# A change to a kernel

A Trainium2 kernel in Tile for eight cores. Each change is traced through the code before it is run; then its result is given, and at the end why.

## The kernel

This version passes the check below.

~~~python
from concourse import mybir
F32 = mybir.dt.float32
BF16 = mybir.dt.bfloat16
F16 = mybir.dt.float16
ALU = mybir.AluOpType
ACT = mybir.ActivationFunctionType
AX = mybir.AxisListType
P = 128
N = 1024
KB = 8
D = 128
LAYERS = 2
OFF_TILE, OFF_NT = 112, 3
DIA_TILE, DIA_NT = 128, 4
def input_shard_spec():
    full = ("core_a", "core_b", "hbm")
    return {"x": (full, None, None), "adj": (full, None, None)}
class Ctx:
    pass
def block_shape(i, j):
    if i == j:
        return DIA_TILE, DIA_NT
    return OFF_TILE, OFF_NT
def col_base(i, j):
    if i == j:
        return (KB - 1) * OFF_NT
    jj = j if j < i else j - 1
    return jj * OFF_NT
NOFF = (KB - 1) * OFF_NT
NCOL = NOFF + DIA_NT
def setup(c, ins):
    nc = c.nc
    cp = c.const
    def row_bc(ap, width, name):
        t = cp.tile([P, width], F32, name=name)
        s = cp.tile([P, width], BF16, name=name + "_b")
        nc.scalar.dma_start(out=s[:], in_=ap.partition_broadcast(P))
        nc.vector.tensor_copy(t[:], s[:])
        return t
    def col(ap, name):
        s = cp.tile([P, 1], BF16, name=name + "_b")
        t = cp.tile([P, 1], F32, name=name)
        nc.scalar.dma_start(out=s[:], in_=ap.rearrange("(p o) -> p o", o=1))
        nc.vector.tensor_copy(t[:], s[:])
        return t
    ones_f = c.work.tile([P, P], F32, name="ones_f", tag="h2")
    nc.gpsimd.memset(ones_f[:], 1.0)
    idf = cp.tile([P, P], F32, name="idf")
    nc.gpsimd.affine_select(out=idf[:], in_=ones_f[:], pattern=[[-1, P]], compare_op=ALU.is_equal, fill=0.0, base=0, channel_multiplier=1)
    c.ident = cp.tile([P, P], BF16, name="ident")
    nc.vector.tensor_copy(c.ident[:], idf[:])
    c.identf = idf
    tri = c.work.tile([P, P], F32, name="tri", tag="y")
    nc.gpsimd.affine_select(out=tri[:], in_=ones_f[:], pattern=[[1, P]], compare_op=ALU.is_ge, fill=0.0, base=0, channel_multiplier=-1)
    c.tri_incl = cp.tile([P, P], BF16, name="tri_incl")
    nc.vector.tensor_copy(c.tri_incl[:], tri[:])
    c.tri_strict = cp.tile([P, P], BF16, name="tri_strict")
    nc.vector.tensor_tensor(c.tri_strict[:], tri[:], idf[:], op=ALU.subtract)
    it = c.work.tile([P, 512], mybir.dt.int32, name="it", tag="t0")
    nc.gpsimd.iota(it[:], pattern=[[1, 512]], base=1, channel_multiplier=0)
    c.iota_s = cp.tile([P, 512], F16, name="iota_s")
    nc.vector.tensor_copy(c.iota_s[:], it[:])
    c.iota_p = cp.tile([P, P], BF16, name="iota_p")
    nc.vector.tensor_copy(c.iota_p[:], it[:, :P])
    itc = cp.tile([P, 1], mybir.dt.int32, name="itc")
    nc.gpsimd.iota(itc[:], pattern=[[1, 1]], base=1, channel_multiplier=1)
    c.col_idx = cp.tile([P, 1], BF16, name="col_idx")
    nc.vector.tensor_copy(c.col_idx[:], itc[:])
    c.ones_row = cp.tile([1, P], BF16, name="ones_row")
    nc.vector.memset(c.ones_row[:], 1.0)
    c.ones_col = cp.tile([P, 1], BF16, name="ones_col")
    nc.vector.memset(c.ones_col[:], 1.0)
    c.neg_half = cp.tile([P, KB], F32, name="neg_half")
    nc.gpsimd.memset(c.neg_half[:], -0.5)
    def load(ap, shape, name):
        t = cp.tile(shape, BF16, name=name)
        nc.scalar.dma_start(out=t[:], in_=ap)
        return t
    def transposed(src, name):
        ps = c.psum.tile([P, P], BF16, name="tp_ps", tag="m")
        nc.tensor.transpose(ps[:], src, c.ident[:])
        t = cp.tile([P, P], BF16, name=name)
        nc.vector.tensor_copy(t[:], ps[:])
        return t
    w0 = load(ins["L0_gnn_W"][:, :], [P, 256], "w0")
    c.w0t = [transposed(w0[:, :P], "w0ta"), transposed(w0[:, P:], "w0tb")]
    c.b0 = load(ins["L0_gnn_b"][:].rearrange("(o d) -> o d", o=1), [1, P], "b0")
    w1 = load(ins["L1_gnn_W"][:, :], [P, P], "w1")
    c.w1t = transposed(w1[:], "w1t")
    c.b1 = row_bc(ins["L1_gnn_b"][:], P, "b1")
    c.we1a, c.we1b, c.be1, c.we2, c.hbe2, c.wu1, c.bu1, c.wu2, c.bu2, c.gamma, c.beta = ([] for _ in range(11))
    for l in range(LAYERS):
        c.we1a.append(load(ins["L2_gnn_We1"][l, :P, :], [P, P], f"we1a{l}"))
        c.we1b.append(load(ins["L2_gnn_We1"][l, P:, :], [P, P], f"we1b{l}"))
        c.be1.append(col(ins["L2_gnn_be1"][l, :], f"be1{l}"))
        c.we2.append(load(ins["L2_gnn_We2"][l, :, :], [P, 1], f"we2{l}"))
        be2 = cp.tile([P, 1], BF16, name=f"be2{l}_b")
        nc.scalar.dma_start(out=be2[:], in_=ins["L2_gnn_be2"][l, :].partition_broadcast(P))
        hb = cp.tile([P, 1], F32, name=f"hbe2{l}")
        nc.vector.tensor_scalar(hb[:], be2[:], 0.5, None, op0=ALU.mult)
        c.hbe2.append(hb)
        c.wu1.append([load(ins["L2_gnn_Wu1"][l, h * P:(h + 1) * P, :], [P, 256], f"wu1{l}{h}") for h in range(2)])
        c.bu1.append([col(ins["L2_gnn_bu1"][l, h * P:(h + 1) * P], f"bu1{l}{h}") for h in range(2)])
        c.wu2.append([load(ins["L2_gnn_Wu2"][l, h * P:(h + 1) * P, :], [P, P], f"wu2{l}{h}") for h in range(2)])
        c.bu2.append(load(ins["L2_gnn_bu2"][l, :].rearrange("(o d) -> o d", o=1), [1, P], f"bu2{l}"))
        c.gamma.append(row_bc(ins["L2_gnn_gamma"][l, :], P, f"gamma{l}"))
        c.beta.append(row_bc(ins["L2_gnn_beta"][l, :], P, f"beta{l}"))
    w3 = load(ins["L3_gnn_W"][:, :], [P, P], "w3")
    w3t = transposed(w3[:], "w3t")
    av = cp.tile([P, 2], BF16, name="av")
    nc.scalar.dma_start(out=av[:], in_=ins["L3_gnn_a"][:, :].rearrange("(t p) o -> p (t o)", p=P))
    ps = c.psum.tile([P, 2], F32, name="wa_ps", tag="m")
    nc.tensor.matmul(ps[:], w3t[:], av[:], start=True, stop=True)
    c.w3x = cp.tile([P, P + 1], BF16, name="w3x")
    nc.vector.tensor_copy(c.w3x[:, :P], w3[:])
    nc.vector.tensor_copy(c.w3x[:, P:P + 1], ps[:, 0:1])
    c.wa2 = cp.tile([P, P], BF16, name="wa2")
    nc.vector.tensor_copy(c.wa2[:], ps[:, 1:2].to_broadcast([P, P]))
def layernorm(c, y, tag):
    nc = c.nc
    st = c.small.tile([P, KB, 6], F32, name="bn_st", tag="bn_st")
    mv = c.small.tile([P, KB, 2], F32, name="bn_mv", tag="bn_mv")
    for k in range(KB):
        nc.vector.bn_stats(st[:, k, :], y[:, k, :])
        nc.vector.bn_aggr(mv[:, k, :], st[:, k, :])
    ve = c.small.tile([P, KB], F32, name="bn_ve", tag="bn_ve")
    nc.vector.tensor_scalar(ve[:], mv[:, :, 1], 1e-5, None, op0=ALU.add)
    rstd = c.small.tile([P, KB], F32, name="bn_rs", tag="bn_rs")
    nc.gpsimd.tensor_tensor(rstd[:], ve[:], c.neg_half[:], op=ALU.pow)
    return mv, rstd
def ln_relu(c, y, out_dtype, tag):
    nc = c.nc
    mv, rstd = layernorm(c, y, tag)
    h = c.work.tile([P, KB, D], out_dtype, name="h_" + tag, tag="h_" + ("f" if out_dtype == F32 else "b"))
    for k in range(KB):
        nc.vector.tensor_scalar(h[:, k, :], y[:, k, :], mv[:, k, 0:1], rstd[:, k:k + 1], op0=ALU.subtract, op1=ALU.mult)
    nc.vector.tensor_scalar(h[:], h[:], 0.0, None, op0=ALU.max)
    return h
def transpose_feat(c, h, name):
    nc = c.nc
    ps = c.psum.tile([P, N], BF16, name="tf_ps", tag="m")
    for k in range(KB):
        nc.tensor.transpose(ps[:, k * P:(k + 1) * P], h[:, k, :], c.ident[:])
    t = c.work.tile([P, N], BF16, name=name, tag="featT")
    nc.scalar.copy(t[:], ps[:])
    return t
def mm_featT(c, lhs, rhs, name):
    nc = c.nc
    out = c.work.tile([P, N], BF16, name=name, tag="aggT")
    for h in range(2):
        ps = c.psum.tile([P, 512], F32, name="agg_ps", tag="m")
        for k in range(KB):
            nc.tensor.matmul(ps[:], lhs[:, k, :], rhs[:, k, h * 512:(h + 1) * 512], start=(k == 0), stop=(k == KB - 1))
        nc.scalar.copy(out[:, h * 512:(h + 1) * 512], ps[:])
    return out
def build_strip(c, adj, mask, maskT, i):
    nc = c.nc
    s = Ctx()
    cnt_ps = c.psum.tile([P, KB], F32, name="cnt_ps", tag="s")
    for j in range(KB):
        nc.tensor.matmul(cnt_ps[:, j:j + 1], maskT[:, j, i * P:(i + 1) * P], c.ones_col[:], start=True, stop=True)
    cnt = c.small.tile([P, KB], BF16, name="cnt", tag="cnt")
    nc.vector.tensor_copy(cnt[:], cnt_ps[:])
    st_ps = c.psum.tile([P, KB], F32, name="st_ps", tag="s")
    nc.tensor.matmul(st_ps[:], c.tri_strict[:], cnt[:], start=True, stop=True)
    start = c.small.tile([P, KB], F32, name="start", tag="start")
    end = c.small.tile([P, KB], F32, name="end", tag="end")
    nc.vector.tensor_copy(start[:], st_ps[:])
    nc.vector.tensor_tensor(end[:], start[:], cnt[:], op=ALU.add)
    posm = c.work.tile([P, KB, P], F16, name="posm", tag="posm")
    for h in range(2):
        pos_ps = c.psum.tile([P, 4, P], F32, name="pos_ps", tag="m")
        for jj in range(4):
            j = h * 4 + jj
            nc.tensor.matmul(pos_ps[:, jj, :], maskT[:, j, i * P:(i + 1) * P], c.tri_incl[:], start=True, stop=True)
        for jj in range(4):
            j = h * 4 + jj
            nc.vector.scalar_tensor_tensor(posm[:, j, :], pos_ps[:, jj, :], start[:, j:j + 1], mask[:, j * P:(j + 1) * P], op0=ALU.add, op1=ALU.mult)
    total = NCAP[i][-1]
    s.pn = c.slots.tile([P, total], BF16, name="pn", tag="pn")
    s.pm = c.slots.tile([P, total], BF16, name="pm", tag="pm")
    idx_ps = c.psum.tile([P, 2, NCOL], F32, name="idx_ps", tag="s")
    for j in range(KB):
        st, nt = block_shape(i, j)
        cap = st * nt
        o = NCAP[i][j]
        gt = c.work.tile([P, cap], BF16, name="gt", tag="gt")
        nc.vector.tensor_scalar(gt[:], c.iota_s[:, :cap], start[:, j:j + 1], None, op0=ALU.is_gt)
        pn = s.pn[:, o:o + cap]
        nc.vector.scalar_tensor_tensor(pn, c.iota_s[:, :cap], end[:, j:j + 1], gt[:], op0=ALU.is_le, op1=ALU.mult)
        rt = c.psum.tile([P, cap], F32, name="rt", tag="z")
        nc.tensor.matmul(rt[:], posm[:, j, :], pn, start=True, stop=True)
        pm = s.pm[:, o:o + cap]
        nc.vector.tensor_tensor(pm, rt[:], c.iota_s[:, :cap], op=ALU.is_equal)
        cb = col_base(i, j)
        for t in range(nt):
            nc.tensor.matmul(idx_ps[:st, 0, cb + t:cb + t + 1], s.pn[:, o + t * st:o + (t + 1) * st], c.col_idx[:], start=True, stop=True)
            nc.tensor.matmul(idx_ps[:st, 1, cb + t:cb + t + 1], s.pm[:, o + t * st:o + (t + 1) * st], c.col_idx[:], start=True, stop=True)
    s.idx = c.idxp.tile([P, 2, NCOL], F32, name="idx", tag="idx")
    nc.vector.tensor_copy(s.idx[:OFF_TILE, :, :NOFF], idx_ps[:OFF_TILE, :, :NOFF])
    nc.vector.tensor_copy(s.idx[:, :, NOFF:], idx_ps[:, :, NOFF:])
    return s
def _ncap():
    out = []
    for i in range(KB):
        o, row = 0, []
        for j in range(KB):
            row.append(o)
            st, nt = block_shape(i, j)
            o += st * nt
        out.append(row + [o])
    return out
NCAP = _ncap()
def gnn_layer(c, l, x, xb, adjT, strips):
    nc = c.nc
    xT = transpose_feat(c, xb, "xT")
    ab = c.work.tile([P, 2, KB, D], BF16, name="ab", tag="ab")
    for q, w in enumerate((c.we1a[l], c.we1b[l])):
        for h in range(2):
            ps = c.psum.tile([P, 4, D], F32, name="ab_ps", tag="m")
            for kk in range(4):
                k = 4 * h + kk
                nc.tensor.matmul(ps[:, kk, :], xT[:, k * P:(k + 1) * P], w[:], start=True, stop=True)
            nc.scalar.copy(ab[:, q, 4 * h:4 * h + 4, :], ps[:])
    msgT = c.work.tile([P, N], BF16, name="msgT", tag="aggT")
    for i in range(KB):
        s = strips[i]
        sc = c.psum.tile([P, NCOL], F32, name="sc", tag="s")
        for j in range(KB):
            st, nt = block_shape(i, j)
            cap = st * nt
            o = NCAP[i][j]
            z = c.psum.tile([P, cap], F32, name="z", tag="z")
            nc.tensor.matmul(z[:], ab[:, 0, i, :], s.pn[:, o:o + cap], start=True, stop=False)
            nc.tensor.matmul(z[:], ab[:, 1, j, :], s.pm[:, o:o + cap], start=False, stop=True)
            zr = c.work.tile([P, cap], BF16, name="zr", tag="zr")
            nc.scalar.activation(zr[:], z[:], ACT.Relu, bias=c.be1[l][:], scale=1.0)
            cb = col_base(i, j)
            for t in range(nt):
                nc.tensor.matmul(sc[:st, cb + t:cb + t + 1], zr[:, t * st:(t + 1) * st], c.we2[l][:], start=True, stop=True)
        w = c.small.tile([P, NCOL], F32, name="w", tag="w")
        for pr, sl in ((OFF_TILE, slice(0, NOFF)), (P, slice(NOFF, NCOL))):
            nc.scalar.activation(w[:pr, sl], sc[:pr, sl], ACT.Tanh, bias=c.hbe2[l][:pr], scale=0.5)
            nc.vector.tensor_scalar(w[:pr, sl], w[:pr, sl], 0.5, 0.5, op0=ALU.mult, op1=ALU.add)
        ut = c.work.tile([P, KB, P], BF16, name="ut", tag="ut")
        for h in range(2):
            u = c.psum.tile([P, 4, P], F32, name="u", tag="u")
            for jj in range(4):
                j = 4 * h + jj
                st, nt = block_shape(i, j)
                cb = col_base(i, j)
                for t in range(nt):
                    q = cb + t
                    am = c.oneh.tile([P, P], BF16, name="am", tag="am")
                    nc.vector.tensor_scalar(am[:st, :], c.iota_p[:st, :], s.idx[:st, 1, q:q + 1], w[:st, q:q + 1], op0=ALU.is_equal, op1=ALU.mult)
                    an = c.oneh.tile([P, P], BF16, name="an", tag="an")
                    nc.gpsimd.tensor_scalar(an[:st, :], c.iota_p[:st, :], s.idx[:st, 0, q:q + 1], None, op0=ALU.is_equal)
                    nc.tensor.matmul(u[:, jj, :], am[:st, :], an[:st, :], start=(t == 0), stop=(t == nt - 1))
            nc.vector.tensor_tensor(ut[:, 4 * h:4 * h + 4, :], u[:], adjT[:, 4 * h:4 * h + 4, i * P:(i + 1) * P], op=ALU.mult)
        mp = c.psum.tile([P, P], F32, name="mp", tag="m")
        for j in range(KB):
            nc.tensor.matmul(mp[:], xb[:, j, :], ut[:, j, :], start=(j == 0), stop=(j == KB - 1))
        nc.scalar.copy(msgT[:, i * P:(i + 1) * P], mp[:])
    h2 = c.work.tile([P, 2, N], BF16, name="h2", tag="h2")
    for kt in range(2):
        for h in range(2):
            ps = c.psum.tile([P, 512], F32, name="h2_ps", tag="m")
            sl = slice(h * 512, (h + 1) * 512)
            nc.tensor.matmul(ps[:], c.wu1[l][0][:, kt * P:(kt + 1) * P], xT[:, sl], start=True, stop=False)
            nc.tensor.matmul(ps[:], c.wu1[l][1][:, kt * P:(kt + 1) * P], msgT[:, sl], start=False, stop=True)
            nc.scalar.activation(h2[:, kt, sl], ps[:], ACT.Relu, bias=c.bu1[l][kt][:], scale=1.0)
    y = c.work.tile([P, KB, D], F32, name="y", tag="y")
    for h in range(2):
        ps = c.psum.tile([P, 4, D], F32, name="y_ps", tag="m")
        for kk in range(4):
            k = 4 * h + kk
            for kt in range(2):
                nc.tensor.matmul(ps[:, kk, :], h2[:, kt, k * P:(k + 1) * P], c.wu2[l][kt][:], start=(kt == 0), stop=False)
            nc.tensor.matmul(ps[:, kk, :], c.ones_row[:], c.bu2[l][:], start=False, stop=True)
        nc.vector.tensor_tensor(y[:, 4 * h:4 * h + 4, :], ps[:], x[:, 4 * h:4 * h + 4, :], op=ALU.add)
    mv, rstd = layernorm(c, y, "l2")
    xn = c.work.tile([P, KB, D], F32, name="xn", tag="h_f")
    for k in range(KB):
        nc.vector.tensor_scalar(xn[:, k, :], y[:, k, :], mv[:, k, 0:1], rstd[:, k:k + 1], op0=ALU.subtract, op1=ALU.mult)
    g = c.gamma[l][:].unsqueeze(1).to_broadcast([P, KB, D])
    b = c.beta[l][:].unsqueeze(1).to_broadcast([P, KB, D])
    nc.gpsimd.tensor_tensor(xn[:], xn[:], g, op=ALU.mult)
    nc.gpsimd.tensor_tensor(xn[:], xn[:], b, op=ALU.add)
    return xn
def process_batch(c, ins, b):
    nc = c.nc
    xin = c.work.tile([P, KB, D], BF16, name="xin", tag="ob")
    nc.sync.dma_start(out=xin[:], in_=ins["x"][b].rearrange("(k p) d -> p k d", p=P))
    adj = c.adjp.tile([P, KB, N], BF16, name="adj", tag="adj")
    for k in range(KB):
        nc.sync.dma_start(out=adj[:, k, :], in_=ins["adj"][b, k * P:(k + 1) * P, :])
    x = c.resid.tile([P, KB, D], F32, name="x", tag="x")
    nc.vector.tensor_copy(x[:], xin[:])
    adjT = c.adjp.tile([P, KB, N], BF16, name="adjT", tag="adjT")
    for j in range(KB):
        ps = c.psum.tile([P, N], BF16, name="adjT_ps", tag="z")
        for k in range(KB):
            nc.tensor.transpose(ps[:, k * P:(k + 1) * P], adj[:, k, j * P:(j + 1) * P], c.ident[:])
        if j % 2:
            nc.vector.tensor_copy(adjT[:, j, :], ps[:])
        else:
            nc.scalar.copy(adjT[:, j, :], ps[:])
    deg_ps = c.psum.tile([P, KB], F32, name="deg_ps", tag="s")
    for k in range(KB):
        for j in range(KB):
            nc.tensor.matmul(deg_ps[:, k:k + 1], adjT[:, j, k * P:(k + 1) * P], c.ones_col[:], start=(j == 0), stop=(j == KB - 1))
    rdeg = c.resid.tile([P, KB], F32, name="rdeg", tag="rdeg")
    nc.vector.reciprocal(rdeg[:], deg_ps[:])
    maskT = c.maskp.tile([P, KB, N], BF16, name="maskT", tag="maskT")
    for j in range(KB):
        nc.vector.tensor_scalar(maskT[:, j, :], adjT[:, j, :], 0.0, None, op0=ALU.not_equal)
    strips = []
    for i in range(KB):
        mask = c.work.tile([P, N], BF16, name="mask", tag="mask")
        nc.vector.tensor_scalar(mask[:], adj[:, i, :], 0.0, None, op0=ALU.not_equal)
        strips.append(build_strip(c, adj, mask, maskT, i))
    h0 = ln_relu(c, x, BF16, "0")
    h0T = transpose_feat(c, h0, "h0T")
    snT = mm_featT(c, h0, adj, "snT")
    t0 = c.work.tile([P, KB, D], F32, name="t0", tag="t0")
    for h in range(2):
        pa = c.psum.tile([P, 4, D], F32, name="pa", tag="m")
        for kk in range(4):
            k = 4 * h + kk
            nc.tensor.matmul(pa[:, kk, :], h0T[:, k * P:(k + 1) * P], c.w0t[0][:], start=True, stop=False)
            nc.tensor.matmul(pa[:, kk, :], c.ones_row[:], c.b0[:], start=False, stop=True)
        nc.scalar.copy(t0[:, 4 * h:4 * h + 4, :], pa[:])
        pb = c.psum.tile([P, 4, D], F32, name="pb", tag="m")
        for kk in range(4):
            k = 4 * h + kk
            nc.tensor.matmul(pb[:, kk, :], snT[:, k * P:(k + 1) * P], c.w0t[1][:], start=True, stop=True)
        for kk in range(4):
            k = 4 * h + kk
            nc.vector.scalar_tensor_tensor(t0[:, k, :], pb[:, kk, :], rdeg[:, k:k + 1], t0[:, k, :], op0=ALU.mult, op1=ALU.add)
    nc.vector.scalar_tensor_tensor(x[:], t0[:], 0.0, x[:], op0=ALU.max, op1=ALU.add)
    h1 = ln_relu(c, x, BF16, "1")
    agT = mm_featT(c, h1, adjT, "agT")
    t1 = c.work.tile([P, KB, D], F32, name="t1", tag="t0")
    for h in range(2):
        pa = c.psum.tile([P, 4, D], F32, name="pa1", tag="m")
        for kk in range(4):
            k = 4 * h + kk
            nc.tensor.matmul(pa[:, kk, :], agT[:, k * P:(k + 1) * P], c.w1t[:], start=True, stop=True)
        for kk in range(4):
            k = 4 * h + kk
            nc.vector.scalar_tensor_tensor(t1[:, k, :], pa[:, kk, :], rdeg[:, k:k + 1], c.b1[:], op0=ALU.mult, op1=ALU.add)
    nc.vector.scalar_tensor_tensor(t1[:], t1[:], 0.01, t1[:], op0=ALU.mult, op1=ALU.max)
    nc.vector.tensor_tensor(x[:], x[:], t1[:], op=ALU.add)
    xg = ln_relu(c, x, F32, "2")
    for l in range(LAYERS):
        xgb = c.work.tile([P, KB, D], BF16, name="xgb", tag="h_b")
        nc.vector.tensor_copy(xgb[:], xg[:])
        xg = gnn_layer(c, l, xg, xgb, adjT, strips)
    nc.vector.tensor_tensor(x[:], x[:], xg[:], op=ALU.add)
    h3 = ln_relu(c, x, BF16, "3")
    h3T = transpose_feat(c, h3, "h3T")
    wh = c.work.tile([P, KB, D], BF16, name="wh", tag="wh")
    wh1 = c.small.tile([P, KB], F32, name="wh1", tag="wh1")
    for k in range(KB):
        ps = c.psum.tile([P, P + 1], F32, name="wh_ps", tag="m")
        nc.tensor.matmul(ps[:], h3T[:, k * P:(k + 1) * P], c.w3x[:], start=True, stop=True)
        nc.scalar.copy(wh[:, k, :], ps[:, :P])
        nc.vector.tensor_copy(wh1[:, k:k + 1], ps[:, P:P + 1])
    wh2 = c.work.tile([P, N], F32, name="wh2", tag="ab")
    for h in range(2):
        ps = c.psum.tile([P, 512], F32, name="wh2_ps", tag="m")
        nc.tensor.matmul(ps[:], c.wa2[:], h3T[:, h * 512:(h + 1) * 512], start=True, stop=True)
        nc.scalar.copy(wh2[:, h * 512:(h + 1) * 512], ps[:])
    ob = c.work.tile([P, KB, D], BF16, name="ob", tag="ob")
    t3 = c.work.tile([P, KB, D], F32, name="t3", tag="t0")
    for k in range(KB):
        dsl = slice(k * P, (k + 1) * P)
        e = c.work.tile([P, N], F32, name="e", tag="h2")
        mb = c.work.tile([P, N], BF16, name="mb", tag="ut")
        nc.vector.tensor_scalar(mb[:], adj[:, k, :], 0.0, -5e12, op0=ALU.is_le, op1=ALU.mult)
        nc.vector.scalar_tensor_tensor(e[:], wh2[:], wh1[:, k:k + 1], adj[:, k, :], op0=ALU.add, op1=ALU.mult)
        ad = c.l3.tile([P, P], F32, name="ad", tag="ad")
        nc.gpsimd.tensor_tensor(ad[:], adj[:, k, dsl], c.identf[:], op=ALU.add)
        nc.vector.scalar_tensor_tensor(e[:, dsl], wh2[:, dsl], wh1[:, k:k + 1], ad[:], op0=ALU.add, op1=ALU.mult)
        nc.vector.tensor_scalar(mb[:, dsl], ad[:], 0.0, -5e12, op0=ALU.is_le, op1=ALU.mult)
        mx = c.small.tile([P, 1], F32, name="mx", tag="mx")
        nc.vector.tensor_tensor_reduce(out=e[:], in0=e[:], in1=mb[:], scale=1.0, scalar=-3e38, op0=ALU.add, op1=ALU.max, accum_out=mx[:])
        nm = c.small.tile([P, 1], F32, name="nm", tag="nm")
        nc.vector.tensor_scalar(nm[:], mx[:], -1.0, None, op0=ALU.mult)
        nc.vector.scalar_tensor_tensor(nm[:], mx[:], -0.2, nm[:], op0=ALU.mult, op1=ALU.min)
        nc.vector.scalar_tensor_tensor(e[:], e[:], 0.2, e[:], op0=ALU.mult, op1=ALU.max)
        pr = c.work.tile([P, N], BF16, name="pr", tag="mask")
        rs = c.small.tile([P, 1], F32, name="rs", tag="rs")
        nc.scalar.activation(pr[:], e[:], ACT.Exp, bias=nm[:], scale=1.0, accum_out=rs[:])
        rr = c.small.tile([P, 1], F32, name="rr", tag="rr")
        nc.vector.reciprocal(rr[:], rs[:])
        ps = c.psum.tile([P, N], BF16, name="pT_ps", tag="z")
        for j in range(KB):
            nc.tensor.transpose(ps[:, j * P:(j + 1) * P], pr[:, j * P:(j + 1) * P], c.ident[:])
        pT = c.work.tile([P, N], BF16, name="pT", tag="posm")
        nc.scalar.copy(pT[:], ps[:])
        po = c.psum.tile([P, D], F32, name="po", tag="u")
        for j in range(KB):
            nc.tensor.matmul(po[:], pT[:, j * P:(j + 1) * P], wh[:, j, :], start=(j == 0), stop=(j == KB - 1))
        nc.vector.tensor_scalar(t3[:, k, :], po[:], rr[:], None, op0=ALU.mult)
    en = c.work.tile([P, KB, D], F32, name="en", tag="y")
    nc.vector.tensor_scalar(en[:], t3[:], 0.0, None, op0=ALU.min)
    nc.scalar.activation(en[:], en[:], ACT.Exp)
    nc.vector.scalar_tensor_tensor(t3[:], t3[:], 0.0, en[:], op0=ALU.max, op1=ALU.add)
    nc.vector.scalar_tensor_tensor(ob[:], t3[:], -1.0, x[:], op0=ALU.add, op1=ALU.add)
    return ob
def kernel(tc, ins, outs):
    nc = tc.nc
    c = Ctx()
    c.nc, c.tc = nc, tc
    out = outs[0]
    with (
        tc.sbuf_pool(name="const", bufs=1) as c.const,
        tc.sbuf_pool(name="resid", bufs=2) as c.resid,
        tc.sbuf_pool(name="adjp", bufs=1) as c.adjp,
        tc.sbuf_pool(name="maskp", bufs=1) as c.maskp,
        tc.sbuf_pool(name="slots", bufs=8) as c.slots,
        tc.sbuf_pool(name="idxp", bufs=16) as c.idxp,
        tc.sbuf_pool(name="work", bufs=1) as c.work,
        tc.sbuf_pool(name="oneh", bufs=6) as c.oneh,
        tc.sbuf_pool(name="l3", bufs=1) as c.l3,
        tc.sbuf_pool(name="small", bufs=3) as c.small,
        tc.psum_pool(name="psum", bufs=2) as c.psum,
    ):
        setup(c, ins)
        for b in range(2):
            ob = process_batch(c, ins, b)
            every = c.maskp.tile([P, 8, N], BF16, name="every", tag="maskT")
            with tc.collective(replica_groups=[list(range(8))], shared_outs=[every[:]], sems=1) as cc:
                (recv,) = cc.sems
                cc.remote_dma_broadcast_einops(every[:], ob[:].rearrange("p k d -> p (k d)"), remote_sem=recv, repeat="R p f -> S p R f")
                cc.wait_inc(recv, 16, acquire=[every[:]])
            for r in range(8):
                nc.sync.dma_start(
                    out=out[2 * r + b].rearrange("(k p) d -> p k d", p=P),
                    in_=every[:, r, :].rearrange("p (k d) -> p k d", d=D),
                )
~~~

## The check

Each version is built for the chip and then run in the instruction-level simulator with its race detector on. The run must end, and the outputs must be finite and agree with the reference within bounds. A version can fail by a data race, a semaphore race, a deadlock, NaN or inf, wrong values, a read of memory that it has not written, or a refusal by the build. The simulator fills memory that was never written with NaN and refuses most reads of bytes that still belong to an earlier tile. Tile gives a tile its slot at its first write; tiles of one tag take their slots in the order in which the code first writes them, while other ready work may be reordered; a deadlock over slots is found when the kernel is built.

## Change 1, to the kernel above

~~~diff
--- before.py
+++ after.py
@@ -12,6 +12,8 @@
 LAYERS = 2
 OFF_TILE, OFF_NT = 112, 3
 DIA_TILE, DIA_NT = 128, 4
+NT = (KB - 1) * OFF_NT + DIA_NT
+POS_BIAS = -1024.0
 def input_shard_spec():
     full = ("core_a", "core_b", "hbm")
     return {"x": (full, None, None), "adj": (full, None, None)}
@@ -21,13 +23,8 @@
     if i == j:
         return DIA_TILE, DIA_NT
     return OFF_TILE, OFF_NT
-def col_base(i, j):
-    if i == j:
-        return (KB - 1) * OFF_NT
-    jj = j if j < i else j - 1
-    return jj * OFF_NT
-NOFF = (KB - 1) * OFF_NT
-NCOL = NOFF + DIA_NT
+def tile_base(i, j):
+    return j * OFF_NT + (DIA_NT - OFF_NT if j > i else 0)
 def setup(c, ins):
     nc = c.nc
     cp = c.const
@@ -43,29 +40,31 @@
         nc.scalar.dma_start(out=s[:], in_=ap.rearrange("(p o) -> p o", o=1))
         nc.vector.tensor_copy(t[:], s[:])
         return t
-    ones_f = c.work.tile([P, P], F32, name="ones_f", tag="h2")
+    ones_f = c.work.tile([P, P], F32, name="ones_f", tag="pr")
     nc.gpsimd.memset(ones_f[:], 1.0)
     idf = cp.tile([P, P], F32, name="idf")
     nc.gpsimd.affine_select(out=idf[:], in_=ones_f[:], pattern=[[-1, P]], compare_op=ALU.is_equal, fill=0.0, base=0, channel_multiplier=1)
     c.ident = cp.tile([P, P], BF16, name="ident")
     nc.vector.tensor_copy(c.ident[:], idf[:])
     c.identf = idf
-    tri = c.work.tile([P, P], F32, name="tri", tag="y")
+    tri = c.work.tile([P, P], F32, name="tri", tag="mb")
     nc.gpsimd.affine_select(out=tri[:], in_=ones_f[:], pattern=[[1, P]], compare_op=ALU.is_ge, fill=0.0, base=0, channel_multiplier=-1)
     c.tri_incl = cp.tile([P, P], BF16, name="tri_incl")
     nc.vector.tensor_copy(c.tri_incl[:], tri[:])
     c.tri_strict = cp.tile([P, P], BF16, name="tri_strict")
     nc.vector.tensor_tensor(c.tri_strict[:], tri[:], idf[:], op=ALU.subtract)
-    it = c.work.tile([P, 512], mybir.dt.int32, name="it", tag="t0")
+    it = c.work.tile([P, 512], mybir.dt.int32, name="it", tag="t4")
     nc.gpsimd.iota(it[:], pattern=[[1, 512]], base=1, channel_multiplier=0)
     c.iota_s = cp.tile([P, 512], F16, name="iota_s")
     nc.vector.tensor_copy(c.iota_s[:], it[:])
-    c.iota_p = cp.tile([P, P], BF16, name="iota_p")
-    nc.vector.tensor_copy(c.iota_p[:], it[:, :P])
-    itc = cp.tile([P, 1], mybir.dt.int32, name="itc")
-    nc.gpsimd.iota(itc[:], pattern=[[1, 1]], base=1, channel_multiplier=1)
-    c.col_idx = cp.tile([P, 1], BF16, name="col_idx")
-    nc.vector.tensor_copy(c.col_idx[:], itc[:])
+    c.iota_b = cp.tile([P, 512], F16, name="iota_b")
+    nc.vector.tensor_scalar(c.iota_b[:], it[:], POS_BIAS, None, op0=ALU.add)
+    c.bias_id = cp.tile([P, P], BF16, name="bias_id")
+    nc.vector.tensor_scalar(c.bias_id[:], idf[:], POS_BIAS, None, op0=ALU.mult)
+    sub = c.work.tile([P, P], F32, name="sub", tag="h_f")
+    nc.gpsimd.affine_select(out=sub[:], in_=ones_f[:], pattern=[[-1, P]], compare_op=ALU.is_equal, fill=0.0, base=-1, channel_multiplier=1)
+    c.dmat = cp.tile([P, P], BF16, name="dmat")
+    nc.vector.tensor_tensor(c.dmat[:], idf[:], sub[:], op=ALU.subtract)
     c.ones_row = cp.tile([1, P], BF16, name="ones_row")
     nc.vector.memset(c.ones_row[:], 1.0)
     c.ones_col = cp.tile([P, 1], BF16, name="ones_col")
@@ -92,7 +91,7 @@
     for l in range(LAYERS):
         c.we1a.append(load(ins["L2_gnn_We1"][l, :P, :], [P, P], f"we1a{l}"))
         c.we1b.append(load(ins["L2_gnn_We1"][l, P:, :], [P, P], f"we1b{l}"))
-        c.be1.append(col(ins["L2_gnn_be1"][l, :], f"be1{l}"))
+        c.be1.append(load(ins["L2_gnn_be1"][l, :].rearrange("(o d) -> o d", o=1), [1, P], f"be1{l}"))
         c.we2.append(load(ins["L2_gnn_We2"][l, :, :], [P, 1], f"we2{l}"))
         be2 = cp.tile([P, 1], BF16, name=f"be2{l}_b")
         nc.scalar.dma_start(out=be2[:], in_=ins["L2_gnn_be2"][l, :].partition_broadcast(P))
@@ -153,115 +152,102 @@
             nc.tensor.matmul(ps[:], lhs[:, k, :], rhs[:, k, h * 512:(h + 1) * 512], start=(k == 0), stop=(k == KB - 1))
         nc.scalar.copy(out[:, h * 512:(h + 1) * 512], ps[:])
     return out
-def build_strip(c, adj, mask, maskT, i):
-    nc = c.nc
-    s = Ctx()
-    cnt_ps = c.psum.tile([P, KB], F32, name="cnt_ps", tag="s")
+def slot_view(big, i, j):
+    st, nt = block_shape(i, j)
+    tb = tile_base(i, j)
+    return big[:, i, tb:tb + nt, :st]
+def build_strip(c, adj, adjT, i):
+    nc = c.nc
+    rows = slice(i * P, (i + 1) * P)
+    mask = c.work.tile([P, N], BF16, name="mask", tag="mask")
+    nc.vector.tensor_scalar(mask[:], adj[:, i, :], 0.0, None, op0=ALU.not_equal)
+    maskT = c.work.tile([P, KB, P], BF16, name="maskT", tag="maskT")
+    nc.vector.tensor_scalar(maskT[:], adjT[:, :, rows], 0.0, None, op0=ALU.not_equal)
+    cnt_ps = c.psum.tile([P, KB], F32, name="cnt_ps", tag="m")
     for j in range(KB):
-        nc.tensor.matmul(cnt_ps[:, j:j + 1], maskT[:, j, i * P:(i + 1) * P], c.ones_col[:], start=True, stop=True)
+        nc.tensor.matmul(cnt_ps[:, j:j + 1], maskT[:, j, :], c.ones_col[:], start=True, stop=True)
     cnt = c.small.tile([P, KB], BF16, name="cnt", tag="cnt")
     nc.vector.tensor_copy(cnt[:], cnt_ps[:])
-    st_ps = c.psum.tile([P, KB], F32, name="st_ps", tag="s")
+    st_ps = c.psum.tile([P, KB], F32, name="st_ps", tag="m")
     nc.tensor.matmul(st_ps[:], c.tri_strict[:], cnt[:], start=True, stop=True)
     start = c.small.tile([P, KB], F32, name="start", tag="start")
-    end = c.small.tile([P, KB], F32, name="end", tag="end")
     nc.vector.tensor_copy(start[:], st_ps[:])
-    nc.vector.tensor_tensor(end[:], start[:], cnt[:], op=ALU.add)
     posm = c.work.tile([P, KB, P], F16, name="posm", tag="posm")
     for h in range(2):
         pos_ps = c.psum.tile([P, 4, P], F32, name="pos_ps", tag="m")
+        nc.tensor.matmul(pos_ps[:], c.bias_id[:], mask[:, h * 512:(h + 1) * 512], start=True, stop=False)
+        nc.tensor.matmul(pos_ps[:], c.tri_strict[:], cnt[:, 4 * h:4 * h + 4].unsqueeze(2).to_broadcast([P, 4, P]), start=False, stop=False)
         for jj in range(4):
-            j = h * 4 + jj
-            nc.tensor.matmul(pos_ps[:, jj, :], maskT[:, j, i * P:(i + 1) * P], c.tri_incl[:], start=True, stop=True)
-        for jj in range(4):
-            j = h * 4 + jj
-            nc.vector.scalar_tensor_tensor(posm[:, j, :], pos_ps[:, jj, :], start[:, j:j + 1], mask[:, j * P:(j + 1) * P], op0=ALU.add, op1=ALU.mult)
-    total = NCAP[i][-1]
-    s.pn = c.slots.tile([P, total], BF16, name="pn", tag="pn")
-    s.pm = c.slots.tile([P, total], BF16, name="pm", tag="pm")
-    idx_ps = c.psum.tile([P, 2, NCOL], F32, name="idx_ps", tag="s")
+            nc.tensor.matmul(pos_ps[:, jj, :], maskT[:, 4 * h + jj, :], c.tri_incl[:], start=False, stop=(jj == 3))
+        nc.scalar.copy(posm[:, 4 * h:4 * h + 4, :], pos_ps[:])
     for j in range(KB):
         st, nt = block_shape(i, j)
         cap = st * nt
-        o = NCAP[i][j]
+        pn = slot_view(c.pn, i, j)
+        pm = slot_view(c.pm, i, j)
         gt = c.work.tile([P, cap], BF16, name="gt", tag="gt")
         nc.vector.tensor_scalar(gt[:], c.iota_s[:, :cap], start[:, j:j + 1], None, op0=ALU.is_gt)
-        pn = s.pn[:, o:o + cap]
-        nc.vector.scalar_tensor_tensor(pn, c.iota_s[:, :cap], end[:, j:j + 1], gt[:], op0=ALU.is_le, op1=ALU.mult)
-        rt = c.psum.tile([P, cap], F32, name="rt", tag="z")
+        pn_ps = c.psum.tile([P, nt, st], F32, name="pn_ps", tag="z")
+        nc.tensor.matmul(pn_ps[:], c.dmat[:], gt[:].rearrange("p (t s) -> p t s", s=st), start=True, stop=True)
+        nc.scalar.copy(pn, pn_ps[:])
+        rt = c.psum.tile([P, nt, st], F32, name="rt", tag="z")
         nc.tensor.matmul(rt[:], posm[:, j, :], pn, start=True, stop=True)
-        pm = s.pm[:, o:o + cap]
-        nc.vector.tensor_tensor(pm, rt[:], c.iota_s[:, :cap], op=ALU.is_equal)
-        cb = col_base(i, j)
-        for t in range(nt):
-            nc.tensor.matmul(idx_ps[:st, 0, cb + t:cb + t + 1], s.pn[:, o + t * st:o + (t + 1) * st], c.col_idx[:], start=True, stop=True)
-            nc.tensor.matmul(idx_ps[:st, 1, cb + t:cb + t + 1], s.pm[:, o + t * st:o + (t + 1) * st], c.col_idx[:], start=True, stop=True)
-    s.idx = c.idxp.tile([P, 2, NCOL], F32, name="idx", tag="idx")
-    nc.vector.tensor_copy(s.idx[:OFF_TILE, :, :NOFF], idx_ps[:OFF_TILE, :, :NOFF])
-    nc.vector.tensor_copy(s.idx[:, :, NOFF:], idx_ps[:, :, NOFF:])
-    return s
-def _ncap():
-    out = []
-    for i in range(KB):
-        o, row = 0, []
-        for j in range(KB):
-            row.append(o)
-            st, nt = block_shape(i, j)
-            o += st * nt
-        out.append(row + [o])
-    return out
-NCAP = _ncap()
-def gnn_layer(c, l, x, xb, adjT, strips):
+        nc.vector.tensor_tensor(pm, rt[:], c.iota_b[:, :cap].rearrange("p (t s) -> p t s", s=st), op=ALU.is_equal)
+def gnn_layer(c, l, xg, xb, adjT):
     nc = c.nc
     xT = transpose_feat(c, xb, "xT")
-    ab = c.work.tile([P, 2, KB, D], BF16, name="ab", tag="ab")
+    ab = c.work.tile([P, 2, KB, D], BF16, name="ab", tag="t4")
     for q, w in enumerate((c.we1a[l], c.we1b[l])):
         for h in range(2):
             ps = c.psum.tile([P, 4, D], F32, name="ab_ps", tag="m")
             for kk in range(4):
                 k = 4 * h + kk
-                nc.tensor.matmul(ps[:, kk, :], xT[:, k * P:(k + 1) * P], w[:], start=True, stop=True)
+                nc.tensor.matmul(ps[:, kk, :], xT[:, k * P:(k + 1) * P], w[:], start=True, stop=(q == 1))
+                if q == 0:
+                    nc.tensor.matmul(ps[:, kk, :], c.ones_row[:], c.be1[l][:], start=False, stop=True)
             nc.scalar.copy(ab[:, q, 4 * h:4 * h + 4, :], ps[:])
     msgT = c.work.tile([P, N], BF16, name="msgT", tag="aggT")
     for i in range(KB):
-        s = strips[i]
-        sc = c.psum.tile([P, NCOL], F32, name="sc", tag="s")
+        sc = c.sc[i % 2]
         for j in range(KB):
             st, nt = block_shape(i, j)
             cap = st * nt
-            o = NCAP[i][j]
-            z = c.psum.tile([P, cap], F32, name="z", tag="z")
-            nc.tensor.matmul(z[:], ab[:, 0, i, :], s.pn[:, o:o + cap], start=True, stop=False)
-            nc.tensor.matmul(z[:], ab[:, 1, j, :], s.pm[:, o:o + cap], start=False, stop=True)
-            zr = c.work.tile([P, cap], BF16, name="zr", tag="zr")
-            nc.scalar.activation(zr[:], z[:], ACT.Relu, bias=c.be1[l][:], scale=1.0)
-            cb = col_base(i, j)
+            tb = tile_base(i, j)
+            z = c.psum.tile([P, nt, st], F32, name="z", tag="z")
+            nc.tensor.matmul(z[:], ab[:, 0, i, :], slot_view(c.pn, i, j), start=True, stop=False)
+            nc.tensor.matmul(z[:], ab[:, 1, j, :], slot_view(c.pm, i, j), start=False, stop=True)
+            zr = c.work2.tile([P, nt, st], BF16, name="zr", tag="zr")
+            nc.scalar.activation(zr[:], z[:], ACT.Relu)
             for t in range(nt):
-                nc.tensor.matmul(sc[:st, cb + t:cb + t + 1], zr[:, t * st:(t + 1) * st], c.we2[l][:], start=True, stop=True)
-        w = c.small.tile([P, NCOL], F32, name="w", tag="w")
-        for pr, sl in ((OFF_TILE, slice(0, NOFF)), (P, slice(NOFF, NCOL))):
-            nc.scalar.activation(w[:pr, sl], sc[:pr, sl], ACT.Tanh, bias=c.hbe2[l][:pr], scale=0.5)
-            nc.vector.tensor_scalar(w[:pr, sl], w[:pr, sl], 0.5, 0.5, op0=ALU.mult, op1=ALU.add)
+                nc.tensor.matmul(sc[:st, tb + t:tb + t + 1], zr[:, t, :], c.we2[l][:], start=True, stop=True)
+        th = c.small.tile([P, NT], F32, name="th", tag="th")
+        nc.scalar.activation(th[:], sc[:], ACT.Tanh, bias=c.hbe2[l][:], scale=0.5)
+        w = c.small.tile([P, NT, 2], BF16, name="w", tag="w")
+        nc.vector.tensor_scalar(w[:], th[:].unsqueeze(2).to_broadcast([P, NT, 2]), 0.5, 0.5, op0=ALU.mult, op1=ALU.add)
         ut = c.work.tile([P, KB, P], BF16, name="ut", tag="ut")
         for h in range(2):
+            t0 = tile_base(i, 4 * h)
+            t1 = tile_base(i, 4 * h + 4) if h == 0 else NT
+            n = t1 - t0
+            nT = c.ring.tile([P, 13, P], BF16, name="nT", tag="nT")
+            mT = c.ring.tile([P, 13, P], BF16, name="mT", tag="mT")
+            nc.sync.dma_start_transpose(out=nT[:, :n, :], in_=c.pn[:, i, t0:t1, :])
+            nc.sync.dma_start_transpose(out=mT[:, :n, :], in_=c.pm[:, i, t0:t1, :])
+            mv = mT[:, :n, :].rearrange("p t (a b) -> p t a b", b=2)
+            nc.vector.tensor_tensor(mv, mv, w[:, t0:t1, :].unsqueeze(2).to_broadcast([P, n, P // 2, 2]), op=ALU.mult)
             u = c.psum.tile([P, 4, P], F32, name="u", tag="u")
             for jj in range(4):
                 j = 4 * h + jj
                 st, nt = block_shape(i, j)
-                cb = col_base(i, j)
+                tb = tile_base(i, j) - t0
                 for t in range(nt):
-                    q = cb + t
-                    am = c.oneh.tile([P, P], BF16, name="am", tag="am")
-                    nc.vector.tensor_scalar(am[:st, :], c.iota_p[:st, :], s.idx[:st, 1, q:q + 1], w[:st, q:q + 1], op0=ALU.is_equal, op1=ALU.mult)
-                    an = c.oneh.tile([P, P], BF16, name="an", tag="an")
-                    nc.gpsimd.tensor_scalar(an[:st, :], c.iota_p[:st, :], s.idx[:st, 0, q:q + 1], None, op0=ALU.is_equal)
-                    nc.tensor.matmul(u[:, jj, :], am[:st, :], an[:st, :], start=(t == 0), stop=(t == nt - 1))
+                    nc.tensor.matmul(u[:, jj, :], mT[:st, tb + t, :], nT[:st, tb + t, :], start=(t == 0), stop=(t == nt - 1))
             nc.vector.tensor_tensor(ut[:, 4 * h:4 * h + 4, :], u[:], adjT[:, 4 * h:4 * h + 4, i * P:(i + 1) * P], op=ALU.mult)
         mp = c.psum.tile([P, P], F32, name="mp", tag="m")
         for j in range(KB):
             nc.tensor.matmul(mp[:], xb[:, j, :], ut[:, j, :], start=(j == 0), stop=(j == KB - 1))
         nc.scalar.copy(msgT[:, i * P:(i + 1) * P], mp[:])
-    h2 = c.work.tile([P, 2, N], BF16, name="h2", tag="h2")
+    h2 = c.work.tile([P, 2, N], BF16, name="h2", tag="t4")
     for kt in range(2):
         for h in range(2):
             ps = c.psum.tile([P, 512], F32, name="h2_ps", tag="m")
@@ -269,7 +255,6 @@
             nc.tensor.matmul(ps[:], c.wu1[l][0][:, kt * P:(kt + 1) * P], xT[:, sl], start=True, stop=False)
             nc.tensor.matmul(ps[:], c.wu1[l][1][:, kt * P:(kt + 1) * P], msgT[:, sl], start=False, stop=True)
             nc.scalar.activation(h2[:, kt, sl], ps[:], ACT.Relu, bias=c.bu1[l][kt][:], scale=1.0)
-    y = c.work.tile([P, KB, D], F32, name="y", tag="y")
     for h in range(2):
         ps = c.psum.tile([P, 4, D], F32, name="y_ps", tag="m")
         for kk in range(4):
@@ -277,52 +262,38 @@
             for kt in range(2):
                 nc.tensor.matmul(ps[:, kk, :], h2[:, kt, k * P:(k + 1) * P], c.wu2[l][kt][:], start=(kt == 0), stop=False)
             nc.tensor.matmul(ps[:, kk, :], c.ones_row[:], c.bu2[l][:], start=False, stop=True)
-        nc.vector.tensor_tensor(y[:, 4 * h:4 * h + 4, :], ps[:], x[:, 4 * h:4 * h + 4, :], op=ALU.add)
-    mv, rstd = layernorm(c, y, "l2")
-    xn = c.work.tile([P, KB, D], F32, name="xn", tag="h_f")
-    for k in range(KB):
-        nc.vector.tensor_scalar(xn[:, k, :], y[:, k, :], mv[:, k, 0:1], rstd[:, k:k + 1], op0=ALU.subtract, op1=ALU.mult)
+        nc.vector.tensor_tensor(xg[:, 4 * h:4 * h + 4, :], ps[:], xg[:, 4 * h:4 * h + 4, :], op=ALU.add)
+    mv, rstd = layernorm(c, xg, "l2")
+    for k in range(KB):
+        nc.vector.tensor_scalar(xg[:, k, :], xg[:, k, :], mv[:, k, 0:1], rstd[:, k:k + 1], op0=ALU.subtract, op1=ALU.mult)
     g = c.gamma[l][:].unsqueeze(1).to_broadcast([P, KB, D])
     b = c.beta[l][:].unsqueeze(1).to_broadcast([P, KB, D])
-    nc.gpsimd.tensor_tensor(xn[:], xn[:], g, op=ALU.mult)
-    nc.gpsimd.tensor_tensor(xn[:], xn[:], b, op=ALU.add)
-    return xn
+    nc.gpsimd.tensor_tensor(xg[:], xg[:], g, op=ALU.mult)
+    nc.gpsimd.tensor_tensor(xg[:], xg[:], b, op=ALU.add)
 def process_batch(c, ins, b):
     nc = c.nc
-    xin = c.work.tile([P, KB, D], BF16, name="xin", tag="ob")
+    xin = c.work.tile([P, KB, D], BF16, name="xin", tag="h_b")
     nc.sync.dma_start(out=xin[:], in_=ins["x"][b].rearrange("(k p) d -> p k d", p=P))
     adj = c.adjp.tile([P, KB, N], BF16, name="adj", tag="adj")
+    adjT = c.adjp.tile([P, KB, N], BF16, name="adjT", tag="adjT")
     for k in range(KB):
         nc.sync.dma_start(out=adj[:, k, :], in_=ins["adj"][b, k * P:(k + 1) * P, :])
+    for k in range(KB):
+        nc.sync.dma_start_transpose(out=adjT[:, :, k * P:(k + 1) * P], in_=ins["adj"][b, k * P:(k + 1) * P, :])
     x = c.resid.tile([P, KB, D], F32, name="x", tag="x")
     nc.vector.tensor_copy(x[:], xin[:])
-    adjT = c.adjp.tile([P, KB, N], BF16, name="adjT", tag="adjT")
-    for j in range(KB):
-        ps = c.psum.tile([P, N], BF16, name="adjT_ps", tag="z")
-        for k in range(KB):
-            nc.tensor.transpose(ps[:, k * P:(k + 1) * P], adj[:, k, j * P:(j + 1) * P], c.ident[:])
-        if j % 2:
-            nc.vector.tensor_copy(adjT[:, j, :], ps[:])
-        else:
-            nc.scalar.copy(adjT[:, j, :], ps[:])
-    deg_ps = c.psum.tile([P, KB], F32, name="deg_ps", tag="s")
+    deg_ps = c.psum.tile([P, KB], F32, name="deg_ps", tag="m")
     for k in range(KB):
         for j in range(KB):
             nc.tensor.matmul(deg_ps[:, k:k + 1], adjT[:, j, k * P:(k + 1) * P], c.ones_col[:], start=(j == 0), stop=(j == KB - 1))
     rdeg = c.resid.tile([P, KB], F32, name="rdeg", tag="rdeg")
     nc.vector.reciprocal(rdeg[:], deg_ps[:])
-    maskT = c.maskp.tile([P, KB, N], BF16, name="maskT", tag="maskT")
-    for j in range(KB):
-        nc.vector.tensor_scalar(maskT[:, j, :], adjT[:, j, :], 0.0, None, op0=ALU.not_equal)
-    strips = []
     for i in range(KB):
-        mask = c.work.tile([P, N], BF16, name="mask", tag="mask")
-        nc.vector.tensor_scalar(mask[:], adj[:, i, :], 0.0, None, op0=ALU.not_equal)
-        strips.append(build_strip(c, adj, mask, maskT, i))
+        build_strip(c, adj, adjT, i)
     h0 = ln_relu(c, x, BF16, "0")
     h0T = transpose_feat(c, h0, "h0T")
     snT = mm_featT(c, h0, adj, "snT")
-    t0 = c.work.tile([P, KB, D], F32, name="t0", tag="t0")
+    t0 = c.work.tile([P, KB, D], F32, name="t0", tag="t4")
     for h in range(2):
         pa = c.psum.tile([P, 4, D], F32, name="pa", tag="m")
         for kk in range(4):
@@ -340,7 +311,7 @@
     nc.vector.scalar_tensor_tensor(x[:], t0[:], 0.0, x[:], op0=ALU.max, op1=ALU.add)
     h1 = ln_relu(c, x, BF16, "1")
     agT = mm_featT(c, h1, adjT, "agT")
-    t1 = c.work.tile([P, KB, D], F32, name="t1", tag="t0")
+    t1 = c.work.tile([P, KB, D], F32, name="t1", tag="t4")
     for h in range(2):
         pa = c.psum.tile([P, 4, D], F32, name="pa1", tag="m")
         for kk in range(4):
@@ -355,7 +326,7 @@
     for l in range(LAYERS):
         xgb = c.work.tile([P, KB, D], BF16, name="xgb", tag="h_b")
         nc.vector.tensor_copy(xgb[:], xg[:])
-        xg = gnn_layer(c, l, xg, xgb, adjT, strips)
+        gnn_layer(c, l, xg, xgb, adjT)
     nc.vector.tensor_tensor(x[:], x[:], xg[:], op=ALU.add)
     h3 = ln_relu(c, x, BF16, "3")
     h3T = transpose_feat(c, h3, "h3T")
@@ -366,21 +337,23 @@
         nc.tensor.matmul(ps[:], h3T[:, k * P:(k + 1) * P], c.w3x[:], start=True, stop=True)
         nc.scalar.copy(wh[:, k, :], ps[:, :P])
         nc.vector.tensor_copy(wh1[:, k:k + 1], ps[:, P:P + 1])
-    wh2 = c.work.tile([P, N], F32, name="wh2", tag="ab")
+    wh2 = c.work.tile([P, N], F32, name="wh2", tag="t4")
     for h in range(2):
         ps = c.psum.tile([P, 512], F32, name="wh2_ps", tag="m")
         nc.tensor.matmul(ps[:], c.wa2[:], h3T[:, h * 512:(h + 1) * 512], start=True, stop=True)
         nc.scalar.copy(wh2[:, h * 512:(h + 1) * 512], ps[:])
-    ob = c.work.tile([P, KB, D], BF16, name="ob", tag="ob")
-    t3 = c.work.tile([P, KB, D], F32, name="t3", tag="t0")
+    ob = c.obt[:, b, :, :]
+    t3 = c.work.tile([P, KB, D], F32, name="t3", tag="h_f")
     for k in range(KB):
         dsl = slice(k * P, (k + 1) * P)
-        e = c.work.tile([P, N], F32, name="e", tag="h2")
-        mb = c.work.tile([P, N], BF16, name="mb", tag="ut")
-        nc.vector.tensor_scalar(mb[:], adj[:, k, :], 0.0, -5e12, op0=ALU.is_le, op1=ALU.mult)
-        nc.vector.scalar_tensor_tensor(e[:], wh2[:], wh1[:, k:k + 1], adj[:, k, :], op0=ALU.add, op1=ALU.mult)
+        adk = c.work.tile([P, N], BF16, name="adk", tag="mask")
+        nc.sync.dma_start(out=adk[:], in_=ins["adj"][b, k * P:(k + 1) * P, :])
+        e = c.work.tile([P, N], F32, name="e", tag="t4")
+        mb = c.work.tile([P, N], BF16, name="mb", tag="mb")
+        nc.vector.tensor_scalar(mb[:], adk[:], 0.0, -5e12, op0=ALU.is_le, op1=ALU.mult)
+        nc.vector.scalar_tensor_tensor(e[:], wh2[:], wh1[:, k:k + 1], adk[:], op0=ALU.add, op1=ALU.mult)
         ad = c.l3.tile([P, P], F32, name="ad", tag="ad")
-        nc.gpsimd.tensor_tensor(ad[:], adj[:, k, dsl], c.identf[:], op=ALU.add)
+        nc.gpsimd.tensor_tensor(ad[:], adk[:, dsl], c.identf[:], op=ALU.add)
         nc.vector.scalar_tensor_tensor(e[:, dsl], wh2[:, dsl], wh1[:, k:k + 1], ad[:], op0=ALU.add, op1=ALU.mult)
         nc.vector.tensor_scalar(mb[:, dsl], ad[:], 0.0, -5e12, op0=ALU.is_le, op1=ALU.mult)
         mx = c.small.tile([P, 1], F32, name="mx", tag="mx")
@@ -389,26 +362,22 @@
         nc.vector.tensor_scalar(nm[:], mx[:], -1.0, None, op0=ALU.mult)
         nc.vector.scalar_tensor_tensor(nm[:], mx[:], -0.2, nm[:], op0=ALU.mult, op1=ALU.min)
         nc.vector.scalar_tensor_tensor(e[:], e[:], 0.2, e[:], op0=ALU.mult, op1=ALU.max)
-        pr = c.work.tile([P, N], BF16, name="pr", tag="mask")
+        pr = c.work.tile([P, N], BF16, name="pr", tag="pr")
         rs = c.small.tile([P, 1], F32, name="rs", tag="rs")
         nc.scalar.activation(pr[:], e[:], ACT.Exp, bias=nm[:], scale=1.0, accum_out=rs[:])
         rr = c.small.tile([P, 1], F32, name="rr", tag="rr")
         nc.vector.reciprocal(rr[:], rs[:])
-        ps = c.psum.tile([P, N], BF16, name="pT_ps", tag="z")
-        for j in range(KB):
-            nc.tensor.transpose(ps[:, j * P:(j + 1) * P], pr[:, j * P:(j + 1) * P], c.ident[:])
-        pT = c.work.tile([P, N], BF16, name="pT", tag="posm")
-        nc.scalar.copy(pT[:], ps[:])
+        pT = c.work.tile([P, KB, P], BF16, name="pT", tag="pT")
+        nc.sync.dma_start_transpose(out=pT[:], in_=pr[:])
         po = c.psum.tile([P, D], F32, name="po", tag="u")
         for j in range(KB):
-            nc.tensor.matmul(po[:], pT[:, j * P:(j + 1) * P], wh[:, j, :], start=(j == 0), stop=(j == KB - 1))
+            nc.tensor.matmul(po[:], pT[:, j, :], wh[:, j, :], start=(j == 0), stop=(j == KB - 1))
         nc.vector.tensor_scalar(t3[:, k, :], po[:], rr[:], None, op0=ALU.mult)
-    en = c.work.tile([P, KB, D], F32, name="en", tag="y")
+    en = c.work.tile([P, KB, D], F32, name="en", tag="t4")
     nc.vector.tensor_scalar(en[:], t3[:], 0.0, None, op0=ALU.min)
     nc.scalar.activation(en[:], en[:], ACT.Exp)
     nc.vector.scalar_tensor_tensor(t3[:], t3[:], 0.0, en[:], op0=ALU.max, op1=ALU.add)
-    nc.vector.scalar_tensor_tensor(ob[:], t3[:], -1.0, x[:], op0=ALU.add, op1=ALU.add)
-    return ob
+    nc.vector.scalar_tensor_tensor(ob, t3[:], -1.0, x[:], op0=ALU.add, op1=ALU.add)
 def kernel(tc, ins, outs):
     nc = tc.nc
     c = Ctx()
@@ -416,27 +385,36 @@
     out = outs[0]
     with (
         tc.sbuf_pool(name="const", bufs=1) as c.const,
-        tc.sbuf_pool(name="resid", bufs=2) as c.resid,
+        tc.sbuf_pool(name="resid", bufs=1) as c.resid,
         tc.sbuf_pool(name="adjp", bufs=1) as c.adjp,
-        tc.sbuf_pool(name="maskp", bufs=1) as c.maskp,
-        tc.sbuf_pool(name="slots", bufs=8) as c.slots,
-        tc.sbuf_pool(name="idxp", bufs=16) as c.idxp,
         tc.sbuf_pool(name="work", bufs=1) as c.work,
-        tc.sbuf_pool(name="oneh", bufs=6) as c.oneh,
+        tc.sbuf_pool(name="work2", bufs=2) as c.work2,
+        tc.sbuf_pool(name="ring", bufs=2) as c.ring,
         tc.sbuf_pool(name="l3", bufs=1) as c.l3,
-        tc.sbuf_pool(name="small", bufs=3) as c.small,
+        tc.sbuf_pool(name="small", bufs=2) as c.small,
         tc.psum_pool(name="psum", bufs=2) as c.psum,
+        tc.psum_pool(name="psc", bufs=1) as c.psc,
     ):
+        slots = c.const.tile([P, 2 * KB, NT, P], BF16, name="slots")
+        c.pn = slots[:, :KB]
+        c.pm = slots[:, KB:]
+        nc.gpsimd.memset(slots[:].rearrange("p k t s -> p (k t) s")[:, :, OFF_TILE:], 0.0)
+        c.sc = []
+        for q in range(2):
+            sc = c.psc.tile([P, NT], F32, name=f"sc{q}")
+            nc.vector.memset(sc[:], 0.0)
+            c.sc.append(sc)
+        c.obt = c.const.tile([P, 2, KB, D], BF16, name="obt")
         setup(c, ins)
         for b in range(2):
-            ob = process_batch(c, ins, b)
-            every = c.maskp.tile([P, 8, N], BF16, name="every", tag="maskT")
-            with tc.collective(replica_groups=[list(range(8))], shared_outs=[every[:]], sems=1) as cc:
-                (recv,) = cc.sems
-                cc.remote_dma_broadcast_einops(every[:], ob[:].rearrange("p k d -> p (k d)"), remote_sem=recv, repeat="R p f -> S p R f")
-                cc.wait_inc(recv, 16, acquire=[every[:]])
-            for r in range(8):
-                nc.sync.dma_start(
-                    out=out[2 * r + b].rearrange("(k p) d -> p k d", p=P),
-                    in_=every[:, r, :].rearrange("p (k d) -> p k d", d=D),
-                )
+            process_batch(c, ins, b)
+        every = slots[:].rearrange("p k t s -> p (k t s)")[:, :8 * 2 * N].rearrange("p (r f) -> p r f", r=8)
+        with tc.collective(replica_groups=[list(range(8))], shared_outs=[every], sems=1) as cc:
+            (recv,) = cc.sems
+            cc.remote_dma_broadcast_einops(every, c.obt[:].rearrange("p b k d -> p (b k d)"), remote_sem=recv, repeat="R p f -> S p R f")
+            cc.wait_inc(recv, 16, acquire=[every])
+        for r in range(8):
+            nc.sync.dma_start(
+                out=out[2 * r:2 * r + 2].rearrange("b (k p) d -> p (b k) d", p=P),
+                in_=every[:, r, :].rearrange("p (k d) -> p k d", d=D),
+            )
~~~

### Trace

1. The hunks, in order.
- Constants: `NT` = 7·3+4 = 25, `POS_BIAS`; `tile_base` replaces `col_base`.
- `setup`: scratch tags become "pr", "mb", "t4", "h_f"; new `iota_b`, `bias_id`, `dmat`; `iota_p` and `col_idx` go; `be1` becomes a [1, P] row.
- `build_strip`: writes the shared `c.pn`/`c.pm`; PSUM tags "m" and "z".
- `gnn_layer`: `ab` and `h2` in tag "t4", `c.sc[i % 2]`, DMA transposes into `nT`/`mT`, `xg` updated in place.
- `process_batch`: `adjT` by DMA transpose; `t0`, `t1`, `wh2`, `e`, `en` in "t4"; `t3` in "h_f"; `adk` reloaded into "mask"; `pT` by DMA transpose.
- `kernel`: `slots`, two fixed `sc` tiles, `obt`, one collective into a view of `slots`.

2. Tile indices. For i=0: j=0 takes columns 0..3, j=1 begins at 3+1=4, j=7 at 22 and ends at 24. For i=4: j=4 takes 12..15 and j=5 starts at 16. For i=7: j=7 takes 21..24. The half split is `tile_base(i, 4)` = 13 for i≤3 and 12 for i≥4, so n is 13 and 12, or 12 and 13. `nT` with 13 tiles holds either half.

3. Does `dmat` reproduce the old `pn`? `sub` keeps 1 where p−1−col = 0, so `dmat[k,k]`=1 and `dmat[k,k-1]`=−1. The product at row p is gt[p]−gt[p+1], which is start[p] < s ≤ start[p+1], and start[p+1] is the old `end[p]`. Row 127 has no successor, so it stays 1 for every slot past the total. For those, `rt` is row 127 of `posm`. An edge there has position at most total−1024 and cannot equal s−1024; a non-edge has a non-negative value, while `iota_b` is at most −512. `pm` is therefore 0, so `mT` is 0 and the surplus slot adds nothing.

4. Accumulation in `pos_ps`. The first matmul covers all 512 columns with start=True; the start broadcast and four `tri_incl` products then add with start=False. The Trainium skill (PSUM) says a matmul without `first_mm` adds where the bit is set, and the first one set all columns. Values such as −1024+336 are exact in F16. The out is [P,4,P] against a 512-wide flat operand: element counts agree, and no printed line decides a rank check.

5. Unwritten bytes? `memset(...[:, :, OFF_TILE:], 0.0)` fills columns 112..127 of all 16·25 tiles. `build_strip` fills 0..111, and all 128 on the diagonal. A transpose of whole 128-column tiles therefore meets written bytes. `sc` is memset over [P, 25] before `th` reads all 128 partitions, and the matmuls write `sc[:st]`. Rows 112 and up may retain finite values from an earlier diagonal, but the product reads only `[:st]`.

6. Transposes. `adjT[s,j,kP+p]` receives adj[kP+p, jP+s], as the deleted PE transposes gave. `pT[s,j,p]` is `pr[p,jP+s]`, right for `pT[:, j, :]` as stationary operand. All are issued from sync, a single stream.

7. Banks. Tags "m", "z", "u" with bufs=2 take six; `sc0` and `sc1` take two; eight in all. Tag "s" has no remaining user.

8. SBUF bytes per partition. Const: 102400 (`slots`) + 4096 (`obt`) + 4130 (masks, iotas, identities) + 2560 + 8232 (two layers) + 1030 = 122448. adjp 32768; resid 4128; work 11·2048 + 2·4096 + 1024 = 31744; work2 2048; ring 4·3328 = 13312; l3 512; small about 1232. The sum is 208192, against about 208 KiB = 212992. Some 4800 bytes remain for padding of small tiles, so space closes narrowly.

9. Tag "t4" in pool `work`, bufs=1, so one slot. Setup's `it` is last read by `iota_b`, before batch tiles. `t0` ends at `scalar_tensor_tensor(x[:], t0[:], ...)` before `t1` is written. `t1` ends at `x[:], t1[:]`. In each layer `ab` is last read by the i=7 `z` matmuls, and `h2` is written only afterwards, once `msgT` is complete. These close in sequence.

10. Next in the same tag comes `wh2 = c.work.tile([P, N], F32, name="wh2", tag="t4")`, written by two scalar copies. Then, inside the k loop, `e = c.work.tile([P, N], F32, name="e", tag="t4")`. Is `wh2` dead by then? The first write of `e` is `scalar_tensor_tensor(e[:], wh2[:], wh1[:, k:k + 1], adk[:], ...)`, which itself reads `wh2`. At k=0 that instruction needs the sole slot for its output, while the slot frees only after all readers of `wh2`, this instruction among them. Later readers are `e[:, dsl]` from `wh2[:, dsl]` and all of k=1..7. The instruction waits on its own completion.

11. Can anything else free that slot? Before the change `wh2` used "ab" and `e` used "h2", two slots. The pool line is `tc.sbuf_pool(name="work", bufs=1)`, and `work2` serves only `zr`. Nothing copies `wh2` elsewhere. The cycle stands in batch 0, on every ordering.

12. Remaining tags. `t3` takes "h_f" after `x += xg`, the last read of `xg`. `adk` takes "mask" after the last strip. `en` in "t4" would follow the last `e`. `xin` in "h_b" is consumed by the copy to `x` before `h0`. None of these holds a second cycle.

13. Collective. `every` covers 16384 of 51200 elements of `slots`, whose local readers are the transposes and `z` matmuls traced before it. `wait_inc(recv, 16, acquire=[every])` precedes the output loads, and `obt` holds both batches. No fault shows in these lines.

14. Weighing: the arithmetic closes, and space is narrow but under the limit. The one certain fault is `e` needing the only "t4" slot while its first write reads `wh2`. Since slot cycles are found at build, a deadlock is forecast as the first failure, ahead of any execution.

Verdict before the run: it deadlocks (chance of passing: 3 in 100).

### Result

The version deadlocked.

~~~text
concourse.bass_interp.DeadlockException: Deadlock detected!
Tile adk_3644 (needed by I-3645, InstDMACopy from kernel.py::350) is waiting for a slot of tag 'mask' of pool 'work' (bufs=1); all of that tag's slots are held by adk_3611.
Tile maskT_4071 (needed by I-4072, InstTensorScalarPtr from kernel.py::165) is waiting for a slot of tag 'maskT' (without tag= or offset=, a tile's tag is its name) of pool 'work' (bufs=1); all of that tag's slots are held by maskT_3971.
Tile x_3900 (needed by I-3901, InstTensorCopy from kernel.py::284) is waiting for a slot of tag 'x' (without tag= or offset=, a tile's tag is its name) of pool 'resid' (bufs=1); all of that tag's slots are held by x_294.
Tile e_3613 (needed by I-3616, InstTensorScalarPtr from kernel.py::354) is waiting for a slot of tag 't4' of pool 'work' (bufs=1); all of that tag's slots are held by wh2_3603.
Tile gt_4021 (needed by I-4022, InstTensorScalarPtr from kernel.py::189) is waiting for a slot of tag 'gt' (without tag= or offset=, a tile's tag is its name) of pool 'work' (bufs=1); all of that tag's slots are held by gt_4013.
If the tiles on a line above must be live at the same time, raise bufs= for their tag or give some of them another tag.
Core 0, ins I-3619, InstTensorScalarPtr from kernel.py::357 deadlocked waiting for instruction I-3616, InstTensorScalarPtr from kernel.py::354 to complete in instruction I-3619
Core 0, ins I-3622, InstCustomDveAnt from kernel.py::360 deadlocked waiting for instruction I-3619, InstTensorScalarPtr from kernel.py::357 to complete in instruction I-3622
Core 0, ins I-3622, InstCustomDveAnt from kernel.py::360 deadlocked waiting for instruction I-3616, InstTensorScalarPtr from kernel.py::354 to complete in instruction I-3622
Core 0, ins I-3624, InstTensorScalarPtr from kernel.py::362 deadlocked waiting for instruction I-3622, InstCustomDveAnt from kernel.py::360 to complete in instruction I-3624
[cut]
~~~

## Trying a fix

Step 10 found this: `e_3613`, needed by I-3616, waits for tag 't4', held by `wh2_3603`, which I-3616 reads. A repair needs separate storage; the 'adj' slot is dead after `snT`, holds 16384 bytes and costs no space.

~~~diff
--- before.py
+++ after.py
@@ -338,5 +338,5 @@
         nc.scalar.copy(wh[:, k, :], ps[:, :P])
         nc.vector.tensor_copy(wh1[:, k:k + 1], ps[:, P:P + 1])
-    wh2 = c.work.tile([P, N], F32, name="wh2", tag="t4")
+    wh2 = c.adjp.tile([P, N], F32, name="wh2", tag="adj")
     for h in range(2):
         ps = c.psum.tile([P, 512], F32, name="wh2_ps", tag="m")
~~~

`wh2` now waits only for the last reads of `adj`, and `e` finds "t4" free after `h2`. Batch 1's `adj` waits for batch 0's last read of `wh2`, which needs nothing from batch 1, so no new cycle arises. The slot already holds 16384 bytes, so the space total does not grow. The risk left is a fault the deadlock hid, in a transpose or the collective; the trace found none there. Chance of passing: 85 in 100.

The patched version passed the check.

The run confirms that a separate slot for `wh2` ends the cycle and that it hid no second fault; it does not cover a chip, where the patched version was not run. The patch cures the fault for the check. It gives up one overlap: batch 1's `adj` load now waits for batch 0's last read of `wh2`. The 'adjT' slot, dead after the second `gnn_layer`, is another place.

## Why change 1 failed

The rule that decides the case is Tile's: a tile takes its slot at its first write, and with `bufs=1` that slot is free only after the last use of the tile that holds it. An instruction that reads the holder and makes the first write of the next tile of that tag can never start. Before the change, "ab" for `wh2` and "h2" for `e` kept the two in separate slots.

On a chip. The build stops while the instructions are being ordered, so no program exists and nothing reaches a chip.

The trace in hindsight. The forecast was right. Step 10 decided it, and step 11 closed the escape by quoting `bufs=1`.

Step 8's term "work 11·2048 + 2·4096 + 1024 = 31744" holds. The eleven 2048-byte tags are "pr", "mb", "mask", "maskT", "posm", "ut", "h_b", "featT", "aggT", "wh" and "pT"; "t4" and "h_f" take 4096 each and "gt" takes 1024. Step 13 is incomplete: its list of the local readers of `slots` leaves out the `rt` matmuls, which read `pn`. They too come before the collective, so its conclusion is unchanged.

Step 8's const items were partly lumped, so its total rests on those sums. The patched version adds no slot and was built, so the space sufficed. Its pass also settles step 4's rank doubt, and its outputs agree with the arithmetic of steps 3 and 6.

To carry over. When a change merges tags, check the first write of each tile against the tile whose slot it must take (with `bufs=1`, the one before it in that tag). If that write is itself a use of the holder, or if any use of the holder depends on that write, directly or through other instructions, the slot can never be freed.
